# A change to a kernel

A Trainium2 kernel in raw Bass for eight cores. Each change is traced through the code before it is run; then its result is given, and at the end why.

## The inputs

From the reference program:

~~~python
kernel_name = 'mk_prb_d1_jaxref_1024_963ab6'
def setup_inputs(seed: int = 0):
    np.random.seed(seed)
    _w = jnp.asarray
    def _L0_attn_setup():
        import jax, jax.numpy as jnp
        import numpy as np
        D_MODEL = 1024
        N_HEADS = 16
        WINDOW = 128
        N_GLOBAL = 1
        DILATION = 1
        B, T = (2, 2048)
        def _combined_mask(T, window, dilation, n_global):
            rows = jnp.arange(T)[:, None]
            cols = jnp.arange(T)[None, :]
            diff = rows - cols
            local = (cols <= rows) & (diff <= window * dilation) & (diff % dilation == 0)
            g = min(n_global, T)
            glob = (rows < g) | (cols < g)
            return local | glob
        key = jax.random.key(seed)
        ks = jax.random.split(key, 9)
        s = 0.02
        return {'x': jax.random.normal(ks[0], (B, T, D_MODEL), jnp.float32), 'Wq': jax.random.normal(ks[1], (D_MODEL, D_MODEL), jnp.float32) * s, 'bq': jnp.zeros((D_MODEL,), jnp.float32), 'Wk': jax.random.normal(ks[2], (D_MODEL, D_MODEL), jnp.float32) * s, 'bk': jnp.zeros((D_MODEL,), jnp.float32), 'Wv': jax.random.normal(ks[3], (D_MODEL, D_MODEL), jnp.float32) * s, 'bv': jnp.zeros((D_MODEL,), jnp.float32), 'Wo': jax.random.normal(ks[4], (D_MODEL, D_MODEL), jnp.float32) * s, 'bo': jnp.zeros((D_MODEL,), jnp.float32)}
    _L0_attn_in = _L0_attn_setup()
    def _L0_ffn_setup():
        import jax, jax.numpy as jnp
        import numpy as np
        DIM = 1024
        EXPERT_DIM = 2048
        N_EXPERTS = 2
        B, T = (4, 2048)
        key = jax.random.key(seed)
        ks = jax.random.split(key, 10)
        s = 0.02
        return {'x': jax.random.normal(ks[0], (B, T, DIM), dtype=jnp.float32), 'W_router': jax.random.normal(ks[1], (DIM, N_EXPERTS), dtype=jnp.float32) * s, 'router_bias': jnp.zeros((N_EXPERTS,), dtype=jnp.float32), 'Wg': jax.random.normal(ks[2], (N_EXPERTS, DIM, EXPERT_DIM), dtype=jnp.float32) * s, 'Wu': jax.random.normal(ks[3], (N_EXPERTS, DIM, EXPERT_DIM), dtype=jnp.float32) * s, 'Wd': jax.random.normal(ks[4], (N_EXPERTS, EXPERT_DIM, DIM), dtype=jnp.float32) * s, 'Sg': jax.random.normal(ks[5], (DIM, EXPERT_DIM), dtype=jnp.float32) * s, 'Su': jax.random.normal(ks[6], (DIM, EXPERT_DIM), dtype=jnp.float32) * s, 'Sd': jax.random.normal(ks[7], (EXPERT_DIM, DIM), dtype=jnp.float32) * s}
    _L0_ffn_in = _L0_ffn_setup()
    _d = {
        "L0_attn_x": _L0_attn_in["x"],
        "L0_attn_Wq": _L0_attn_in["Wq"],
        "L0_attn_bq": _L0_attn_in["bq"],
        "L0_attn_Wk": _L0_attn_in["Wk"],
        "L0_attn_bk": _L0_attn_in["bk"],
        "L0_attn_Wv": _L0_attn_in["Wv"],
        "L0_attn_bv": _L0_attn_in["bv"],
        "L0_attn_Wo": _L0_attn_in["Wo"],
        "L0_attn_bo": _L0_attn_in["bo"],
        "L0_ffn_W_router": _L0_ffn_in["W_router"],
        "L0_ffn_router_bias": _L0_ffn_in["router_bias"],
        "L0_ffn_Wg": _L0_ffn_in["Wg"],
        "L0_ffn_Wu": _L0_ffn_in["Wu"],
        "L0_ffn_Wd": _L0_ffn_in["Wd"],
        "L0_ffn_Sg": _L0_ffn_in["Sg"],
        "L0_ffn_Su": _L0_ffn_in["Su"],
        "L0_ffn_Sd": _L0_ffn_in["Sd"],
    }
    _x0 = _d["L0_attn_x"]
    _d["L0_attn_x"] = jax.random.normal(jax.random.fold_in(jax.random.key(seed), 1), (8, 2048, 1024), dtype=_x0.dtype)
    del _x0
    return _d
~~~

## The kernel

This version passes the check below. Parts that the changes do not touch are left out, as marked.

~~~python
import numpy as np
import concourse.bass as bass
import concourse.mybir as mybir
from concourse.bass_utils import run_bass_kernel_spmd
F32 = mybir.dt.float32
BF16 = mybir.dt.bfloat16
I32 = mybir.dt.int32
AF = mybir.ActivationFunctionType
ALU = mybir.AluOpType
T = 2048
D = 1024
NH = 16
NP = NH // 2
F = 2048
NE = 2
EPS = 1e-5
# ... lines 17 to 22 stand in the diff
GSLOTS = 256
NS = T + 128
NTS = NS // 128
NJ = 2 * NTS
NZ, NY = 6, 4
LAST_N = 16 * NG - 1
GB = (5, 0, 1, 2)
UB = (6, 3, 4, 7)
DB = (5, 6, 0, 3)
TWO_ONES = 1.0 + 0x3F80 / 2.0 ** 23
class Signal:
    def __init__(self, nc, name, known):
        self.sem = nc.alloc_semaphore(name)
        self.name = name
# ... lines 37 to 39 left out
    def tick(self, *event, by=1):
        self.value += by
        self.now[event] = self.value
        return by
    def at(self, *event):
        if self.known is None:
            return 1
        return self.known[self.name][event]
# ... lines 48 to 82 left out
def emit(nc, known):
    signals = []
    def signal(name):
        signals.append(Signal(nc, name, known))
        return signals[-1]
    def dram(n, sh, dt=F32, kind="ExternalInput"):
        return nc.dram_tensor(n, sh, dt, kind=kind).ap()
    dx = dram("x", [T, D])
    dWqk = dram("Wqk", [NP, 128, 2048])
    dWv = dram("Wv", [2, 128, 4096])
    dWo = dram("Wo", [2, 128, 4096])
    dbv = dram("bv", [1, D])
    dbo = dram("bo", [1, D])
# ... lines 96 to 99 left out
    dcst = dram("cst", [128, 119])
    dtri = dram("tri", [128, 128])
    dmask = dram("mask", [128, 1024])
    dident = dram("ident", [128, 128])
    dout = dram("out", [T, D], F32, "ExternalOutput")
    dxn = dram("xns", [T, D], BF16, "Internal")
# ... lines 106 to 110 left out
    def part(t, lo, shape, dt=None):
        dt = dt or BF16
        n = int(np.prod(shape))
        size = 4 if dt == F32 else 2
        v = t[:, lo // 2:lo // 2 + n * size // 2]
        if dt == F32:
            v = v.bitcast(F32)
        if len(shape) == 2:
            v = v.rearrange("p (a b) -> p a b", a=shape[0])
        elif len(shape) == 3:
            v = v.rearrange("p (a b c) -> p a b c", a=shape[0], b=shape[1])
        return v
    xr = S("xr", [128, 16384], BF16)
    hTr = S("hT", [128, 32768], BF16)
    a0, a1 = S("a0", [128, 8192], BF16), S("a1", [128, 8192], BF16)
    e0, e1 = S("e0", [128, 4096], BF16), S("e1", [128, 4096], BF16)
    e2, e3 = S("e2", [128, 8192], BF16), S("e3", [128, 8192], BF16)
    gur = S("gur", [128, 8192], BF16)
    misc = S("misc", [128, 6144], BF16)
    xnT = part(xr, 0, [8, T])
# ... lines 131 to 138 stand in the diff
    Kp = [part(e2, 4096 * i, [T]) for i in range(2)]
    wqk = [part(e2, 8192 + 4096 * i, [2, 8, 128]) for i in range(2)]
    E0 = [part(e3, 4096 * i, [T]) for i in range(2)]
    V0 = part(e3, 8192, [NP, 2, 128])
    ust = [part(e0, 0, [T], F32), part(e2, 8192, [T], F32)]
    wo = [part(e0, 0, [8, 512]), part(e1, 0, [8, 512])]
# ... lines 145 to 150 stand in the diff
    mask = part(misc, 7168, [2, 512])
    bob = part(misc, 0, [D], F32)
    xst = [part(misc, 4096 + 2048 * i, [512], F32) for i in range(2)]
    sto = [part(misc, 8192 + 2048 * i, [512], F32) for i in range(2)]
    xs7 = part(xr, 0, [7, NS])
    xsl = part(gur, 0, [NS])
    nat = [part(gur, 4608 + 2048 * i, [D]) for i in range(2)]
    hr = [part(hTr, 2 * NS * f, [NS]) for f in range(15)] + [part(a0, 0, [NS])]
    raw = [e0, e2[:, 0:4096]]
    sel = [part(e2, 8192 + 4096 * i, [2048]) for i in range(2)] + [part(e1, 4096 * i, [2048]) for i in range(2)]
    draw = [[e3, a1], [e2, gur]]
    dsel = [[part(gur, 4608, [4096]), part(a0, 4608, [4096])]] + [
        [part(xr, 16384 * i, [4096]), part(xr, 16384 * i + 8192, [4096])] for i in range(2)]
    zrow = [part(misc, 2048 * i, [512], F32) for i in range(NZ)]
    yout = [part(e0, 2048 * i, [512], F32) for i in range(NY)]
    tri = part(e3, 12288, [128])
    onesb = part(e3, 12544, [128])
    padi = part(e3, 13120, [34], F32).bitcast(I32)
    pay = part(e3, 13264, [32], F32).bitcast(I32).rearrange("p (a b) -> p a b", a=16)
    slotf = part(e3, 13392, [2, 16], F32)
    sloti = part(e3, 13520, [16], F32).bitcast(I32)
    h0b = part(e3, 13584, [16])
# ... lines 173 to 180 left out
    ident = S("ident_s", [128, 128], BF16)
    P0 = part(misc, 11264, [16, 32])
    row0 = K0z
    cst = S("cst_s", [128, 119], F32)
    wrs = cst[:, 85:101].rearrange("p (t e) -> p t e", t=8)
    rbs, bqk = cst[:, 101:103], cst[:, 103:119]
    wrd = S("wrd", [128, 8], F32)
    wrHL = S("wrHL", [128, 8, 2], BF16)
    thr = S("thr", [128, 1], F32)
    stat = S("stat", [128, 4, 16], F32)
    dhl = S("dhl", [128, 16, 2], F32)
    rtr = S("rtr", [128, 6, 16], F32)
    kons = S("kons", [128, 1], F32)
    den0 = S("den0", [128, 16], F32)
# ... lines 195 to 208 stand in the diff
    pad_out, slot_out, slot_in = signal("pad_out"), signal("slot_out"), signal("slot_in")
    nat_in = [signal("nat_in0"), signal("nat_in1")]
    raw_in = [signal("raw_in0"), signal("raw_in1")]
    draw_in = [signal("draw_in0"), signal("draw_in1")]
# ... lines 213 to 218 stand in the diff
    fill_mm, fill_act, fill_vec = signal("fill_mm"), signal("fill_act"), signal("fill_vec")
    k0_vec = signal("k0_vec")
    sc_mm, exp_act = signal("sc_mm"), signal("exp_act")
    msk_vec, msk_pool = signal("msk_vec"), signal("msk_pool")
    pv_mm, den_act, nrm_vec = signal("pv_mm"), signal("den_act"), signal("nrm_vec")
    o0_mm, o0_vec = signal("o0_mm"), signal("o0_vec")
    g_mm, g_act = signal("g_mm"), signal("g_act")
    u_mm, u_vec = signal("u_mm"), signal("u_vec")
    d_mm, d_vec = signal("d_mm"), signal("d_vec")
    xb_pool = signal("xb_pool")
    slot_vec = signal("slot_vec")
    xs_mm, xs_act = signal("xs_mm"), signal("xs_act")
    sel_vec, sel_act = signal("sel_vec"), signal("sel_act")
    dsel_act, dsel_vec = signal("dsel_act"), signal("dsel_vec")
    rg_mm, ru_mm, rg_act, ru_vec = signal("rg_mm"), signal("ru_mm"), signal("rg_act"), signal("ru_vec")
    rd_mm, rd_vec = signal("rd_mm"), signal("rd_vec")
# ... lines 235 to 240 left out
    def xs(td, lo, hi):
        return xs7[:, td, lo:hi] if td < 7 else xsl[:, lo:hi]
# ... lines 243 to 247 left out
        return dh, t, dh * NG + t // 2
    def last_tile(d):
        dh, g = divmod(d, NG)
        return NTS * dh + min(2 * g + 1, NTS - 1)
    def down_copy(d):
        return dsel[0] if d == 0 else dsel[1 + d % 2]
    def down_copy_before(d):
        return None if d < 3 else last_tile(d - 2)
    def by_quarter(t):
        return t[:, :].rearrange("p (q c) -> p q c", q=2)
    def v_dst(nt, ih):
        return V[:, nt, 768 * ih:768 * ih + 768].rearrange("p (a b) -> p a b", a=4)
    def tensor_program(pe):
# ... lines 261 to 282 stand in the diff
            if nt == 0:
                pe.wait_ge(set_vec.sem, set_vec.at("wrL"))
            for td in range(8):
                mm = pe.matmul(pb[4][:, 2 * nt:2 * nt + 2], xnT[:, td, 128 * nt:128 * (nt + 1)], wrHL[:, td, :],
                               start=(td == 0), stop=(td == 7))
            mm.then_inc(ln_mm.sem, ln_mm.tick("rt", nt))
        def fill(key, i, last):
            bank = fill_bank(key)
            if i == 0:
                before = BEFORE[key]
                if before is not None:
                    if before[0] in "es":
                        pe.wait_ge(fill_act.sem, fill_act.at(*before))
                    else:
                        pe.wait_ge(fill_vec.sem, fill_vec.at(*before))
            if key[0] in "qk":
                kind, it, n = key
                if i == 0:
                    if kind == "q" and n == 0:
                        pe.wait_ge(wqk_in[it % 2].sem, 16 * (it // 2 + 1))
                    if it == 0:
                        pe.wait_ge(ln_act.sem, ln_act.at("xnT", 4 * n + 3))
                mm = pe.matmul(bank[:], wqk[it % 2][:, 0 if kind == "q" else 1, i, :], xnT[:, i, 512 * n:512 * (n + 1)],
                               start=(i == 0), stop=(i == 7))
# ... lines 307 to 313 stand in the diff
                f, n = key[1:]
                if i == 0 and n == 0:
                    pe.wait_ge(gu_in[f].sem, 16)
                mm = pe.matmul(bank[:], gu[f][:, 1, i, :], xnT[:, i, 512 * n:512 * (n + 1)],
                               start=(i == 0), stop=(i == 7))
            elif key[0] == "e":
                it, c = key[1:]
                lo = 256 if c == 0 else 0
                pe.wait_ge(k0_vec.sem, k0_vec.at("k", it))
                pe.wait_ge(fill_vec.sem, fill_vec.at("q", it, c))
                mm = pe.matmul(bank[:, lo:512], K0z[it % 2][:], Qp[it % 2][:, 512 * c + lo:512 * (c + 1)],
                               start=True, stop=True)
            elif key[0] == "s":
# ... lines 327 to 329 left out
                for kt in range(16):
                    mm = pe.matmul(bank[:, 2 * kt:2 * kt + 2], Kp[it % 2][:, 128 * kt:128 * (kt + 1)],
                                   Q0z[it % 2][:], start=True, stop=True)
            else:
                pe.wait_ge(slot_vec.sem, slot_vec.at("h0b"))
                pe.wait_ge(set_vec.sem, set_vec.at("ones"))
                pe.wait_ge(tri_in.sem, 16)
                pe.matmul(bank[:, 0:16], tri, h0b, start=True, stop=False, skip_group_check=True)
                for nt in range(NT):
                    mm = pe.matmul(bank[:, 1 + nt:17], onesb, h0b[:, nt:nt + 1].broadcast_to([128, 16 - nt]),
                                   start=False, stop=(nt == NT - 1), skip_group_check=True)
            if last:
                mm.then_inc(fill_mm.sem, fill_mm.tick(*key))
        def scores(G):
            it, s = divmod(G, 8)
            if G == 0:
                pe.wait_ge(v_vec.sem, v_vec.at(NT - 1))
# ... lines 347 to 354 left out
            for kt in (2 * s, 2 * s + 1):
                n = 256 if kt < 15 else 128
                for hh in range(2):
                    rows = slice(64 * hh, 64 * hh + 64)
                    mm = pe.matmul(pb[hh][:, 256 * (kt % 2):256 * (kt % 2) + n], Kp[it % 2][rows, 128 * kt:128 * (kt + 1)],
                                   Qp[it % 2][rows, 128 * kt:128 * kt + n], start=True, stop=True)
            mm.then_inc(sc_mm.sem, sc_mm.tick(G))
        def pv(G):
# ... lines 363 to 369 left out
            if G == 8 * 4:
                pe.wait_ge(fill_vec.sem, fill_vec.at("v", NT - 1))
# ... lines 372 to 378 left out
            for hh in range(2):
                mm = pe.matmul(chunk_bank(G)[:, 256 * hh + 128:256 * hh + 256], stationary(2 * s + 1, hh),
                               P[hh][:, 256:384], start=False, stop=(s == 0), skip_group_check=True)
            if s >= 1:
# ... lines 383 to 387 left out
                for hh in range(2):
                    mm = pe.matmul(chunk_bank(G)[:, 256 * hh:256 * hh + 256], V0[:, it, hh, :],
                                   E0[it % 2][:, 256 * s:256 * (s + 1)],
                                   start=False, stop=True, skip_group_check=True)
            mm.then_inc(pv_mm.sem, pv_mm.tick(G))
# ... lines 393 to 399 left out
        for nt in range(NT):
            if nt + 1 < NT:
# ... lines 402 to 416 left out
        def row0_out():
# ... lines 418 to 420 left out
            for half in range(2):
                for kt in range(16):
                    for j in range(4):
                        it = 4 * half + j
                        mm = pe.matmul(pb[7][32 * j:32 * j + 32, 192 * half:192 * half + 192], P0[:, kt, :],
                                       V[:, kt, 192 * it:192 * it + 192], start=(kt == 0), stop=(kt == 15))
            mm.then_inc(o0_mm.sem, o0_mm.tick("out"))
        def row0_transposes():
            pe.wait_ge(o0_vec.sem, o0_vec.at("row"))
            for half in range(2):
                lo = 768 + 128 * half
                mm = pe.transpose(pb[7].bitcast(BF16)[:, lo:lo + 128], row0[half][:], ident[:])
            mm.then_inc(o0_mm.sem, o0_mm.tick("T"))
        def gate(k):
# ... lines 435 to 445 left out
            for td in range(8):
                mm = pe.matmul(pb[GB[k % 4]][:], gu[f % 4][:, 0, td, :], xnT[:, td, 512 * n:512 * (n + 1)],
                               start=(td == 0), stop=(td == 7))
            mm.then_inc(g_mm.sem, g_mm.tick(k))
        def up(k):
# ... lines 451 to 455 left out
            for td in range(8):
                mm = pe.matmul(pb[UB[k % 4]][:], gu[f % 4][:, 1, td, :], xnT[:, td, 512 * n:512 * (n + 1)],
                               start=(td == 0), stop=(td == 7))
            mm.then_inc(u_mm.sem, u_mm.tick(k))
        def down(m):
# ... lines 461 to 479 left out
            for f in range(16):
                mm = pe.matmul(bank[:], hT[:, f, 128 * nt:128 * (nt + 1)], wd[dh][:, f, :],
                               start=False, stop=(f == 15))
            mm.then_inc(d_mm.sem, d_mm.tick(m))
        def gathered_transposes(t):
# ... lines 485 to 490 left out
            for td in range(8):
                mm = pe.transpose(tile[:, 128 * td:128 * (td + 1)], nat[t % 2][:, 128 * td:128 * (td + 1)], ident[:])
            mm.then_inc(xs_mm.sem, xs_mm.tick(t))
        def routed_up(n):
# ... lines 495 to 508 left out
            for td in range(8):
                mm = pe.matmul(pb[GB[n % 4]][:, 0:width], wts[:, 0, td, :], xs(td, cols.start, cols.stop),
                               start=(td == 0), stop=(td == 7))
            mm.then_inc(rg_mm.sem, rg_mm.tick(n))
# ... lines 513 to 518 left out
            for td in range(8):
                mm = pe.matmul(pb[UB[n % 4]][:, 0:width], wts[:, 1, td, :], xs(td, cols.start, cols.stop),
                               start=(td == 0), stop=(td == 7))
            mm.then_inc(ru_mm.sem, ru_mm.tick(n))
        def routed_down(j):
# ... lines 524 to 538 left out
            for f in range(16):
                w = down_copy(d)[f // 8][:, 512 * (f % 8):512 * (f % 8) + 512]
                mm = pe.matmul(bank[:], hr[f][:, 128 * t:128 * (t + 1)], w, start=(f == 0), stop=(f == 15))
            mm.then_inc(rd_mm.sem, rd_mm.tick(j))
# ... lines 543 to 554 left out
        for n in range(16 * NG):
            routed_up(n)
        for j in range(NJ):
            routed_down(j)
    def vector_program(v):
        v.memset(onesb, 1.0).then_inc(set_vec.sem, set_vec.tick("ones"))
        v.memset(kons[:], EPS).then_inc(set_vec.sem, set_vec.tick("kons"))
        def router_weights():
            v.wait_ge(cst_in.sem, 16)
            v.tensor_sub(thr[:], rbs[:, 1:2], rbs[:, 0:1]).then_inc(set_vec.sem, set_vec.tick("thr"))
            v.tensor_sub(wrd[:], wrs[:, :, 0], wrs[:, :, 1]).then_inc(set_vec.sem, set_vec.tick("wrd"))
            v.wait_ge(set_vec.sem, set_vec.at("wrd"))
            v.tensor_copy(wrHL[:, :, 0], wrd[:]).then_inc(set_vec.sem, set_vec.tick("wrH"))
            v.wait_ge(set_vec.sem, set_vec.at("wrH"))
# ... lines 569 to 579 stand in the diff
            st = stat[:, nt % 4, :]
            v.wait_ge(ln_vec.sem, ln_vec.at("var", nt))
            v.wait_ge(ln_act.sem, ln_act.at("rstd", nt))
            v.scalar_tensor_tensor(out=st[:, 15:16], in0=st[:, 12:13], scalar=-1.0, in1=st[:, 14:15],
                                   op0=ALU.mult, op1=ALU.mult).then_inc(ln_vec.sem, ln_vec.tick("shift", nt))
        def v_evac(nt, ih, bank):
            return v.tensor_tensor(v_dst(nt, ih).rearrange("p a (b c) -> p a b c", b=3)[:, :, 0:3:2, :],
                                   bank.rearrange("p (a b c) -> p a b c", a=4, b=2),
                                   bvb[:, 512 * ih:512 * (ih + 1)].rearrange("p (a b c) -> p a b c", a=4, b=2),
                                   ALU.add)
        def slots(key):
            v.wait_ge(fill_mm.sem, fill_mm.at(*key))
            v.wait_ge(slot_vec.sem, slot_vec.at("top"))
            v.tensor_add(slotf[:, 1, :], slotf[:, 0, :], fill_bank(key)[:, 0:16]).then_inc(slot_vec.sem, slot_vec.tick("f"))
# ... lines 594 to 597 left out
            v.tensor_scalar(out=cut[:, 0:8], in0=cst[:, 16:24], scalar1=n0, scalar2=256.0,
# ... lines 599 to 606 left out
            v.tensor_scalar(out=gsel[:, 0:8], in0=cst[:, 77:85], scalar1=l0, scalar2=2048.0,
# ... lines 608 to 622 left out
        def fill_evac(key):
# ... lines 624 to 639 left out
            elif key[0] == "k":
                it, n = key[1:]
                v.wait_ge(fill_mm.sem, fill_mm.at(*key))
                v.tensor_scalar(out=Kp[it % 2][:, 512 * n:512 * (n + 1)], in0=fill_bank(key)[:],
                                scalar1=bqk[:, 8 + it:9 + it], scalar2=None, op0=ALU.add).then_inc(
                    fill_vec.sem, fill_vec.tick(*key))
                if n == 0:
                    v.wait_ge(fill_vec.sem, fill_vec.at(*key))
                    if it < 2:
                        v.wait_ge(set_pool.sem, set_pool.at("K0z"))
                    for hh in range(2):
                        rows = slice(64 * hh, 64 * hh + 64)
                        k0_op = v.tensor_copy(K0z[it % 2][rows, hh:hh + 1], Kp[it % 2][rows, 0:1])
# ... lines 653 to 658 stand in the diff
                v.wait_ge(fill_mm.sem, fill_mm.at(*key))
                v.tensor_copy(ust[f][:, 512 * n:512 * (n + 1)], fill_bank(key)[:]).then_inc(
                    fill_vec.sem, fill_vec.tick(*key))
            elif key[0] == "r":
                slots(key)
# ... lines 664 to 688 stand in the diff
            rt_vec.sem, rt_vec.tick("dhl"))
        v.wait_ge(rt_vec.sem, rt_vec.at("dhl"))
        v.tensor_add(rtr[:, 0, :], dhl[:, :, 0], dhl[:, :, 1]).then_inc(rt_vec.sem, rt_vec.tick("delta"))
        def router():
            v.wait_ge(rt_vec.sem, rt_vec.at("delta"))
            v.tensor_scalar(out=rtr[:, 3, :], in0=rtr[:, 0, :], scalar1=thr[:, 0:1], scalar2=None,
                            op0=ALU.is_ge).then_inc(rt_vec.sem, rt_vec.tick("h0"))
            v.wait_ge(rt_act.sem, rt_act.at("e"))
            v.tensor_scalar_add(rtr[:, 1, :], rtr[:, 1, :], 1.0).then_inc(rt_vec.sem, rt_vec.tick("e1"))
            v.wait_ge(rt_vec.sem, rt_vec.at("e1"))
            v.reciprocal(rtr[:, 2, :], rtr[:, 1, :]).then_inc(rt_vec.sem, rt_vec.tick("s0"))
            v.wait_ge(rt_vec.sem, rt_vec.at("s0"))
            for e in range(NE):
# ... lines 702 to 720 left out
            v.tensor_copy(pay[:, :, 0], cst[:, 25:41]).then_inc(slot_vec.sem, slot_vec.tick("pay"))
            v.tensor_mul(slotf[:, 0, :], rtr[:, 3, :], cst[:, 0:16]).then_inc(slot_vec.sem, slot_vec.tick("top"))
# ... lines 723 to 726 left out
            for dh in range(2):
                v.tensor_scalar(out=row2[:, dh, :], in0=tok[:], scalar1=2.0, scalar2=float(dh),
                                op0=ALU.mult, op1=ALU.add).then_inc(slot_vec.sem, slot_vec.tick("row2", dh))
        def mask_mul(i):
            n = 512 if i % 16 < 14 else 384
            v.wait_ge(exp_act.sem, exp_act.at(i))
            if i == 0:
                v.wait_ge(mask_in.sem, 16)
            P = pt[i % NPT]
            v.tensor_mul(P[:, 0:n], P[:, 0:n], mask[:, 0 if i % 16 == 0 else 1, 0:n]).then_inc(
                msk_vec.sem, msk_vec.tick(i))
        def normalize(c):
            it, cc = divmod(c, 8)
# ... lines 740 to 745 stand in the diff
        for G in range(NDS):
            mask_mul(2 * G)
            for half in range(2):
                for key, i, last in STEPS[G][half]:
                    if last:
                        fill_evac(key)
            if G >= 1:
                normalize(G - 1)
            if G == 10:
                router()
            if G == 45:
                slot_rows()
        normalize(NDS - 1)
        def row0_out():
# ... lines 760 to 762 left out
            for half in range(2):
                heads = pb[7][:, 192 * half:192 * half + 192].rearrange("p (a b) -> p a b", a=3)[:, 0:3:2, :]
                row = v.tensor_scalar(out=row0[half].rearrange("p (a b) -> p a b", a=2), in0=heads,
                                      scalar1=den0[:, half:half + 1], scalar2=None, op0=ALU.mult)
            row.then_inc(o0_vec.sem, o0_vec.tick("row"))
        def row0_columns():
            v.wait_ge(o0_mm.sem, o0_mm.at("T"))
            for half in range(2):
                for hh in range(2):
                    rows = slice(64 * hh, 64 * hh + 64)
                    lo = 768 + 136 * half + hh
                    column = v.tensor_copy(aTh[half][rows, :, 0], pb[7].bitcast(BF16)[rows, lo:lo + 103:34])
# ... lines 775 to 850 left out
            if j == last_tile(d) and 1 <= d and d + 2 < 2 * NG and (d + 2) % NG < NG - 1:
                down_select(d + 2)
            y_evac(j)
    def scalar_program(s):
        def rstd(nt):
            st = stat[:, nt % 4, :]
            s.wait_ge(ln_vec.sem, ln_vec.at("var", nt))
            if nt == 0:
                s.wait_ge(set_vec.sem, set_vec.at("kons"))
            s.activation(st[:, 14:15], st[:, 13:14], AF.Ln, bias=kons[:, 0:1], scale=1.0).then_inc(
                ln_act.sem, ln_act.tick("ln", nt))
            s.wait_ge(ln_act.sem, ln_act.at("ln", nt))
            s.activation(st[:, 14:15], st[:, 14:15], AF.Exp, scale=-0.5).then_inc(ln_act.sem, ln_act.tick("rstd", nt))
# ... lines 864 to 873 stand in the diff
            s.copy(xnT[:, :, 128 * nt:128 * (nt + 1)], pbT[nt % 2].rearrange("p (t c) -> p t c", t=8)).then_inc(
                ln_act.sem, ln_act.tick("xnT", nt))
        def fill_evac(key):
            if key[0] == "e":
                it, c = key[1:]
                lo = 256 if c == 0 else 0
                s.wait_ge(fill_mm.sem, fill_mm.at(*key))
                if it < 2 and c == 0:
                    s.wait_ge(set_pool.sem, set_pool.at("E0", it))
                s.activation(E0[it % 2][0:2, 512 * c + lo:512 * (c + 1)], fill_bank(key)[0:2, lo:512],
                             AF.Exp, scale=0.125).then_inc(fill_act.sem, fill_act.tick(*key))
            elif key[0] == "s":
                it = key[1]
                s.wait_ge(fill_mm.sem, fill_mm.at(*key))
                if it == 0:
# ... lines 889 to 909 stand in the diff
            if c >= 2:
                s.wait_ge(nrm_vec.sem, nrm_vec.at(c - 2))
            s.activation(lnd[c % 2][0:64, :], bank[64:128, 0:256], AF.Ln)
            s.activation(lnd[c % 2][64:128, :], bank[0:64, 256:512], AF.Ln).then_inc(den_act.sem, den_act.tick("ln", c))
            s.wait_ge(den_act.sem, den_act.at("ln", c))
            s.activation(rec[c % 2], lnd[c % 2][:], AF.Exp, scale=-1.0).then_inc(den_act.sem, den_act.tick("rec", c))
        def exp(i):
            n = 512 if i % 16 < 14 else 384
            s.wait_ge(sc_mm.sem, sc_mm.at(i // 2))
            s.activation(pt[i % NPT][:, 0:n], pb[i % 2][:, 0:n], AF.Exp, scale=0.125).then_inc(
                exp_act.sem, exp_act.tick(i))
        for G in range(NDS):
            exp(2 * G)
# ... lines 923 to 931 left out
            if G == 9:
                s.wait_ge(rt_vec.sem, rt_vec.at("delta"))
                s.activation(rtr[:, 1, :], rtr[:, 0, :], AF.Exp, scale=-1.0).then_inc(rt_act.sem, rt_act.tick("e"))
# ... lines 935 to 964 left out
            f, cols = rn(n)
            s.wait_ge(rg_mm.sem, rg_mm.at(n))
            s.activation(hr[f][:, cols], pb[GB[n % 4]][:, 0:cols.stop - cols.start], AF.Silu).then_inc(
                rg_act.sem, rg_act.tick(n))
            if n % NG == NG - 4:
                select(n + 3)
            if n == LAST_N - 8:
                down_select(0)
        for d in range(1, 2 * NG):
            down_select(d)
    def gpsimd_program(g):
        def load_wqk(it):
            if it >= 2:
# ... lines 978 to 987 stand in the diff
            v_set = g.memset(vones[:, nt, 1:3 * NP:3, :], TWO_ONES)
            if nt == 0:
                for i in range(2):
                    g.memset(Q0z[i][:], 0.0)
                g.memset(P0.rearrange("p a b -> p (a b)"), 1.0).then_inc(set_pool.sem, set_pool.tick("P0"))
                g.memset(K0z[0][:], 0.0)
                g.memset(K0z[1][:], 0.0).then_inc(set_pool.sem, set_pool.tick("K0z"))
            if nt == 9:
                load_wqk(1)
# ... lines 997 to 1007 stand in the diff
        g.memset(V0.rearrange("p a b c -> p (a b c)"), 0.0).then_inc(set_pool.sem, set_pool.tick("V0"))
        def mask_mul(i):
            n = 512 if i % 16 < 14 else 384
            g.wait_ge(exp_act.sem, exp_act.at(i))
            P = pt[i % NPT]
            g.tensor_mul(P[:, 0:n], P[:, 0:n], mask[:, 0 if i % 16 == 1 else 1, 0:n]).then_inc(
                msk_pool.sem, msk_pool.tick(i))
        def load_gu(f):
            if f >= 6:
                g.wait_ge(u_mm.sem, u_mm.at(4 * (f - 4) + 3))
            elif f >= 4:
                g.wait_ge(g_mm.sem, g_mm.at(4 * (f - 4) + 3))
            g.dma_start(out=gu[f % 4].rearrange("p a t d -> p (a t d)"), in_=dGUs[f]).then_inc(gu_in[f % 4].sem, 16)
# ... lines 1021 to 1026 left out
        def gather(t):
# ... lines 1028 to 1031 left out
            g.indirect_dma_start(nat[t % 2], None, dxn, bass.IndirectOffsetOnAxis(ap=tok[:, t:t + 1], axis=0),
# ... lines 1033 to 1040 left out
        def load_draw(dh, piece):
            half, q = divmod(piece, 4)
# ... lines 1043 to 1048 left out
            g.dma_start(out=draw[dh][half][:, 2048 * q:2048 * q + 2048],
                        in_=dDr[dh, half, :, 2048 * q:2048 * q + 2048]).then_inc(draw_in[dh].sem, 16)
        def fetch_z(j):
            dh, t, d = rj(j)
            if j >= NZ:
                g.wait_ge(rd_vec.sem, rd_vec.at(j - NZ))
            g.indirect_dma_start(zrow[j % NZ], None, dz, bass.IndirectOffsetOnAxis(ap=row2[:, dh, t:t + 1], axis=0),
                                 bounds_check=last_row, oob_is_err=False).then_inc(zrow_in[j % NZ].sem, 16)
        def store_y(j):
            dh, t, d = rj(j)
            g.wait_ge(rd_vec.sem, rd_vec.at(j))
            g.indirect_dma_start(out_rows, bass.IndirectOffsetOnAxis(ap=row2[:, dh, t:t + 1], axis=0), yout[j % NY],
                                 None, bounds_check=last_row, oob_is_err=False).then_inc(y_out[j % NY].sem, 16)
        g.wait_ge(mask_in.sem, 16)
        for i in range(NST):
            if i % 16 == 2 and i < 16 * 6:
                load_wqk(i // 16 + 2)
# ... lines 1066 to 1071 stand in the diff
                mask_mul(i)
            if i == 44:
                g.wait_ge(slot_vec.sem, slot_vec.at("i"))
                g.wait_ge(slot_vec.sem, slot_vec.at("pay"))
                g.wait_ge(pad_out.sem, 16)
            if 44 <= i < 76 and i % 2 == 0:
                place((i - 44) // 2)
        g.wait_ge(u_vec.sem, u_vec.at(7))
        g.wait_ge(pv_mm.sem, pv_mm.at(8 * NP - 1))
        for dh in range(2):
            g.dma_start(out=wo[dh].rearrange("p t d -> p (t d)"), in_=dWo[dh]).then_inc(wo_in.sem, 16)
        for f in range(4, 16):
            load_gu(f)
            if f == 6:
# ... lines 1086 to 1089 left out
        for i in range(4):
            g.wait_ge(xn_out[i].sem, 64)
        for m in range(32):
            if m == 0:
                g.wait_ge(bo_in.sem, 16)
# ... lines 1095 to 1109 left out
            fetch_z(j)
        for f in range(4, 16):
            load_raw(f)
            if f < 12:
                load_draw(0, f - 4)
        for piece in range(4):
            load_draw(1, piece)
        for j in range(NJ):
            store_y(j)
            if j + NZ < NJ:
                fetch_z(j + NZ)
            if j == last_tile(0):
                for piece in range(4, 8):
                    load_draw(1, piece)
# ... lines 1124 to 1139 stand in the diff
        row = V[0:1, 0, :].rearrange("p (a b) -> p a b", a=NP)
        def key0_rows(ih):
            for hh in range(2):
                sy.dma_start(out=V0[hh:hh + 1, 4 * ih:4 * ih + 4, hh, :],
                             in_=row[:, 4 * ih:4 * ih + 4, 64 * hh:64 * hh + 128]).then_inc(v0_in[ih].sem, 16)
        sy.wait_ge(v_vec.sem, v_vec.at(0))
        key0_rows(0)
        sy.wait_ge(fill_vec.sem, fill_vec.at("v", 0))
        key0_rows(1)
        sy.wait_ge(slot_out.sem, 256)
        sy.dma_start(out=slt[:], in_=dslot.rearrange("(s p) c -> p s c", p=128)).then_inc(slot_in.sem, 16)
        sy.wait_ge(nrm_vec.sem, nrm_vec.at(8 * NP - 1))
        sy.dma_start(out=bob, in_=dbo.broadcast_to([128, D])).then_inc(bo_in.sem, 16)
        def load_x(m):
            dh, nt = divmod(m, 16)
            if m >= 2:
                sy.wait_ge(d_vec.sem, d_vec.at(m - 2))
            sy.dma_start(out=xst[m % 2], in_=dx[128 * nt:128 * (nt + 1), 512 * dh:512 * (dh + 1)]).then_inc(
# ... lines 1158 to 1160 left out
        for m in range(32):
            dh, nt = divmod(m, 16)
            sy.wait_ge(d_vec.sem, d_vec.at(m))
            sy.dma_start(out=dz.rearrange("(t a) d -> t a d", a=2)[128 * nt:128 * (nt + 1), dh, :],
# ... lines 1165 to 1179 left out
def kernel(L0_attn_x, L0_attn_Wq, L0_attn_bq, L0_attn_Wk, L0_attn_bk, L0_attn_Wv,
# ... lines 1181 to 1200 left out
    t = 128 * np.arange(NT)[None, :] + p
    pad = np.tile(np.array([[2.0 * T, 0.0]], np.float32), (128, NTS))
    groups = GSLOTS * np.arange(9)[None, :]
    cst = np.zeros((128, 119), np.float32)
    cst[:, 0:16], cst[:, 16:24], cst[:, 25:41], cst[:, 41:75] = T - 1 - t, groups[:, 1:] - 127, t, pad
    cst[:, 77:85] = groups[:, :8]
    cst[:, 85:101] = rows(L0_ffn_W_router).transpose(1, 0, 2).reshape(128, 16)
    cst[:, 101:103] = arr(L0_ffn_router_bias, (1, NE))
    cst[:, 103:111], cst[:, 111:119] = arr(L0_attn_bq).reshape(8, 128).T, arr(L0_attn_bk).reshape(8, 128).T
    com = {
        "Wqk": arr(np.stack([by_pair(L0_attn_Wq), by_pair(L0_attn_Wk)], axis=2), (NP, 128, 2048)),
        "Wv": by_half(arr(L0_attn_Wv).T), "Wo": by_half(arr(L0_attn_Wo).T),
        "bv": arr(L0_attn_bv, (1, D)), "bo": arr(L0_attn_bo, (1, D)),
# ... lines 1214 to 1216 left out
        "cst": cst, "tri": (p < np.arange(128)[None, :]).astype(np.float32),
        "mask": _masks(), "ident": np.eye(128, dtype=np.float32),
# ... lines 1219 to 1223 left out
~~~

## The check

Each version is built for the chip and then run in the instruction-level simulator with its race detector on. The run must end, and the outputs must be finite and agree with the reference within bounds. A version can fail by a data race, a semaphore race, a deadlock, NaN or inf, wrong values, a read of memory that it has not written, or a refusal by the build. The simulator fills memory that was never written with NaN and refuses most reads of bytes that still belong to an earlier tile.

## Change 1, to the kernel above

~~~diff
--- before.py
+++ after.py
@@ -17,6 +17,7 @@
 NT = T // 128
 VR = 192 * NP
 NPT = 4
+NX = 5
 NST = 16 * NP
 NDS = 8 * NP
 NG = 9
@@ -131,8 +132,10 @@
     aTh = [part(a0, 0, [4, T]), part(a1, 0, [4, T])]
     wv = [part(a1, 8192 * ih, [8, 512]) for ih in range(2)]
     hT = part(hTr, 0, [16, T])
-    stx = [part(hTr, 4096 * i, [D], F32) for i in range(3)] + [part(e3, 0, [D], F32)]
-    xnb = [part(hTr, 12288 + 2048 * i, [D]) for i in range(2)] + [part(e3, 4096 + 2048 * i, [D]) for i in range(2)]
+    stx = [part(hTr, 4096 * i, [D], F32) for i in range(3)] + [part(e3, 4096 * i, [D], F32) for i in range(2)]
+    xnb = [part(a0, 2048 * i, [D]) for i in range(8)] + [part(gur, 4096 + 2048 * i, [D]) for i in range(6)] + [
+        part(hTr, 12288 + 2048 * i, [D]) for i in range(2)]
+    wvf = [part(a1, 8192 + 4096 * i, [1024], F32) for i in range(2)] + [part(e1, 4096 * i, [1024], F32) for i in range(2)]
     V = part(hTr, 16384, [NT, VR])
     vones = part(hTr, 16384, [NT * VR // 2], F32).rearrange("p (k a b) -> p k a b", k=NT, a=3 * NP)
     Qp = [part(e0, 0, [T]), part(e1, 0, [T])]
@@ -145,6 +148,7 @@
     wd = [part(e2, 0, [16, 512]), part(e3, 0, [16, 512])]
     gu = [part(gur, 4096 * i, [2, 8, 128]) for i in range(4)]
     bvb = part(gur, 0, [D], F32)
+    identf = part(misc, 5120, [128], F32)
     pt = [part(misc, 1024 * i, [512]) for i in range(NPT)]
     rec = [part(misc, 5120 + 1024 * i, [256], F32) for i in range(2)]
     lnd = [part(misc, 9216 + 1024 * i, [256], F32) for i in range(2)]
@@ -195,14 +199,14 @@
     pb = [nc.alloc_psum_tensor(f"pb{i}", [128, 512], F32).ap() for i in range(8)]
     pbT = [pb[3].bitcast(BF16), pb[7].bitcast(BF16)]
     ident_in, mask_in = signal("ident_in"), signal("mask_in")
-    x_in = [signal(f"x_in{i}") for i in range(4)]
-    wv_in = [signal(f"wv_in{i}") for i in range(3)]
+    x_in = [signal(f"x_in{i}") for i in range(NX)]
+    wvf_in, wv_in = [signal(f"wvf_in{i}") for i in range(4)], signal("wv_in")
     wqk_in = [signal(f"wqk_in{i}") for i in range(2)]
     v0_in = [signal("v0_in0"), signal("v0_in1")]
     gu_in = [signal(f"gu_in{i}") for i in range(4)]
     wo_in = signal("wo_in")
     wd_in = [signal(f"wd_in{i}") for i in range(2)]
-    bv_in, bo_in = signal("bv_in"), signal("bo_in")
+    bv_in, bo_in = [signal("bv_in0"), signal("bv_in1")], signal("bo_in")
     xr_in = [signal("xr_in0"), signal("xr_in1")]
     z_out = [signal("z_out0"), signal("z_out1")]
     cst_in, tri_in, xn_out = signal("cst_in"), signal("tri_in"), [signal(f"xn_out{i}") for i in range(4)]
@@ -213,6 +217,7 @@
     zrow_in = [signal(f"zrow_in{i}") for i in range(NZ)]
     y_out = [signal(f"y_out{i}") for i in range(NY)]
     set_pool, set_vec = signal("set_pool"), signal("set_vec")
+    wv_pool = signal("wv_pool")
     ln_vec, ln_act, ln_mm = signal("ln_vec"), signal("ln_act"), signal("ln_mm")
     v_mm, v_vec = signal("v_mm"), signal("v_vec")
     rt_vec, rt_act = signal("rt_vec"), signal("rt_act")
@@ -261,22 +266,20 @@
         def transposes(nt):
             pe.wait_ge(ln_act.sem, ln_act.at("xn", nt))
             if nt == 0:
-                pe.wait_ge(ident_in.sem, 16)
+                pe.wait_ge(set_vec.sem, set_vec.at("ident"))
             if nt >= 2:
                 pe.wait_ge(ln_act.sem, ln_act.at("xnT", nt - 2))
             for td in range(8):
-                mm = pe.transpose(pbT[nt % 2][:, 128 * td:128 * (td + 1)], xnb[nt % 4][:, 128 * td:128 * (td + 1)],
+                mm = pe.transpose(pbT[nt % 2][:, 128 * td:128 * (td + 1)], xnb[nt][:, 128 * td:128 * (td + 1)],
                                   ident[:])
             mm.then_inc(ln_mm.sem, ln_mm.tick("xnT", nt))
         def first_v(nt):
             pe.wait_ge(ln_act.sem, ln_act.at("xnT", nt))
-            if nt == 0:
-                pe.wait_ge(wv_in[0].sem, 16)
             if nt >= 3:
                 pe.wait_ge(v_vec.sem, v_vec.at(nt - 3))
             for td in range(8):
-                if nt == 0 and td == 4:
-                    pe.wait_ge(wv_in[2].sem, 16)
+                if nt == 0 and td % 2 == 0:
+                    pe.wait_ge(wv_pool.sem, wv_pool.at(td // 2))
                 mm = pe.matmul(pb[nt % 3][:], xnT[:, td, 128 * nt:128 * (nt + 1)], wv[0][:, td, :],
                                start=(td == 0), stop=(td == 7))
             mm.then_inc(v_mm.sem, v_mm.tick(nt))
@@ -307,7 +310,7 @@
             elif key[0] == "v":
                 nt = key[1]
                 if nt == 0 and i == 0:
-                    pe.wait_ge(wv_in[1].sem, 16)
+                    pe.wait_ge(wv_in.sem, 16)
                 mm = pe.matmul(bank[:], xnT[:, i, 128 * nt:128 * (nt + 1)], wv[1][:, i, :],
                                start=(i == 0), stop=(i == 7))
             elif key[0] == "u":
@@ -569,11 +572,11 @@
             v.tensor_sub(wrHL[:, :, 1], wrd[:], wrHL[:, :, 0]).then_inc(set_vec.sem, set_vec.tick("wrL"))
         def stats(nt):
             st = stat[:, nt % 4, :]
-            v.wait_ge(x_in[nt % 4].sem, 16 * (nt // 4 + 1))
+            v.wait_ge(x_in[nt % NX].sem, 16 * (nt // NX + 1))
             if nt >= 4:
                 v.wait_ge(ln_act.sem, ln_act.at("xn", nt - 4))
-            v.bn_stats(st[:, 0:6], stx[nt % 4][:, 0:512])
-            v.bn_stats(st[:, 6:12], stx[nt % 4][:, 512:1024]).then_inc(ln_vec.sem, ln_vec.tick("bn", nt))
+            v.bn_stats(st[:, 0:6], stx[nt % NX][:, 0:512])
+            v.bn_stats(st[:, 6:12], stx[nt % NX][:, 512:1024]).then_inc(ln_vec.sem, ln_vec.tick("bn", nt))
             v.wait_ge(ln_vec.sem, ln_vec.at("bn", nt))
             v.bn_aggr(st[:, 12:14], st[:, 0:12]).then_inc(ln_vec.sem, ln_vec.tick("var", nt))
         def shift(nt):
@@ -653,6 +656,8 @@
                     k0_op.then_inc(k0_vec.sem, k0_vec.tick("k", it))
             elif key[0] == "v":
                 v.wait_ge(fill_mm.sem, fill_mm.at(*key))
+                if key[1] == 0:
+                    v.wait_ge(bv_in[1].sem, 16)
                 v_evac(key[1], 1, fill_bank(key)).then_inc(fill_vec.sem, fill_vec.tick(*key))
             elif key[0] == "u":
                 f, n = key[1:]
@@ -664,25 +669,31 @@
         def first_v_evac(nt):
             v.wait_ge(v_mm.sem, v_mm.at(nt))
             if nt == 0:
-                v.wait_ge(bv_in.sem, 16)
+                v.wait_ge(bv_in[0].sem, 16)
             v_evac(nt, 0, pb[nt % 3]).then_inc(v_vec.sem, v_vec.tick(nt))
+        def first_qk_evac(nt):
             if nt % 4 == 3:
                 fill_evac(("q", 0, nt // 4))
                 fill_evac(("k", 0, nt // 4))
+        router_weights()
+        v.wait_ge(ident_in.sem, 16)
+        v.tensor_copy(ident[:], identf).then_inc(set_vec.sem, set_vec.tick("ident"))
         stats(0)
         shift(0)
         stats(1)
         shift(1)
-        router_weights()
         stats(2)
         for nt in range(NT):
-            if nt + 3 < NT:
-                stats(nt + 3)
             if nt + 2 < NT:
                 shift(nt + 2)
             if nt >= 1:
                 first_v_evac(nt - 1)
+            if nt + 3 < NT:
+                stats(nt + 3)
+            if nt >= 1:
+                first_qk_evac(nt - 1)
         first_v_evac(NT - 1)
+        first_qk_evac(NT - 1)
         v.tensor_copy(padi, cst[:, 41:75]).then_inc(set_vec.sem, set_vec.tick("padi"))
         v.wait_ge(ln_mm.sem, ln_mm.at("rt", NT - 1))
         v.tensor_copy(dhl[:], pb[4][:, 0:32].rearrange("p (a b) -> p a b", a=16)).then_inc(
@@ -740,6 +751,9 @@
             bank = chunk_bank(c)
             R = rec[c % 2]
             v.wait_ge(den_act.sem, den_act.at("rec", c))
+            if c == 0:
+                v.wait_ge(xn_out[0].sem, 64)
+                v.wait_ge(xn_out[1].sem, 64)
             v.tensor_mul(aTh[it // 4][0:64, it % 4, 256 * cc:256 * (cc + 1)], bank[0:64, 0:256], R[0:64, :])
             v.tensor_mul(aTh[it // 4][64:128, it % 4, 256 * cc:256 * (cc + 1)], bank[64:128, 256:512], R[64:128, :]).then_inc(
                 nrm_vec.sem, nrm_vec.tick(c))
@@ -864,10 +878,7 @@
         def apply(nt):
             st = stat[:, nt % 4, :]
             s.wait_ge(ln_vec.sem, ln_vec.at("shift", nt))
-            if nt >= 4:
-                s.wait_ge(ln_mm.sem, ln_mm.at("xnT", nt - 4))
-                s.wait_ge(xn_out[nt % 4].sem, 16 * (nt // 4))
-            s.activation(xnb[nt % 4], stx[nt % 4], AF.Identity, bias=st[:, 15:16], scale=st[:, 14:15]).then_inc(
+            s.activation(xnb[nt], stx[nt % NX], AF.Identity, bias=st[:, 15:16], scale=st[:, 14:15]).then_inc(
                 ln_act.sem, ln_act.tick("xn", nt))
         def xnt_evac(nt):
             s.wait_ge(ln_mm.sem, ln_mm.at("xnT", nt))
@@ -889,21 +900,22 @@
                     s.wait_ge(set_pool.sem, set_pool.at("P0"))
                 s.activation(P0[:, :, 2 * it:2 * it + 2], fill_bank(key)[:, 0:32].rearrange("p (a b) -> p a b", a=16),
                              AF.Exp, scale=0.125).then_inc(fill_act.sem, fill_act.tick(*key))
-        s.dma_start(out=cst[:], in_=dcst).then_inc(cst_in.sem, 16)
         s.wait_ge(set_vec.sem, set_vec.at("kons"))
         s.activation(lnd[0][:, 0:1], kons[:, 0:1], AF.Ln)
         rstd(0)
         apply(0)
-        s.dma_start(out=bvb, in_=dbv.broadcast_to([128, D])).then_inc(bv_in.sem, 16)
+        s.dma_start(out=bvb[:, 0:512], in_=dbv[:, 0:512].broadcast_to([128, 512])).then_inc(bv_in[0].sem, 16)
         rstd(1)
         apply(1)
         rstd(2)
         for nt in range(NT):
             xnt_evac(nt)
+            if nt + 2 < NT:
+                apply(nt + 2)
             if nt + 3 < NT:
                 rstd(nt + 3)
-            if nt + 2 < NT:
-                apply(nt + 2)
+            if nt == 12:
+                s.dma_start(out=bvb[:, 512:1024], in_=dbv[:, 512:1024].broadcast_to([128, 512])).then_inc(bv_in[1].sem, 16)
         def den_rec(c):
             bank = chunk_bank(c)
             s.wait_ge(pv_mm.sem, pv_mm.at(c))
@@ -978,10 +990,10 @@
                 g.wait_ge(fill_mm.sem, fill_mm.at("k", it - 2, 3))
             g.dma_start(out=wqk[it % 2].rearrange("p a t d -> p (a t d)"), in_=dWqk[it]).then_inc(
                 wqk_in[it % 2].sem, 16)
-        g.dma_start(out=ident[:], in_=dident).then_inc(ident_in.sem, 16)
-        for half in range(2):
-            g.dma_start(out=wv[0].rearrange("p t d -> p (t d)")[:, 2048 * half:2048 * half + 2048],
-                        in_=dWv[0, :, 2048 * half:2048 * half + 2048]).then_inc(wv_in[2 * half].sem, 16)
+        for i in range(4):
+            g.wait_ge(wvf_in[i].sem, 16)
+            g.tensor_copy(wv[0][:, 2 * i:2 * i + 2, :], wvf[i].rearrange("p (t d) -> p t d", t=2)).then_inc(
+                wv_pool.sem, wv_pool.tick(i))
         load_wqk(0)
         for nt in range(NT):
             g.wait_ge(ln_act.sem, ln_act.at("xn", nt))
@@ -997,11 +1009,10 @@
             if nt == 11:
                 g.dma_start(out=mask.rearrange("p a b -> p (a b)"), in_=dmask).then_inc(mask_in.sem, 16)
             if nt == 13:
-                g.dma_start(out=wv[1].rearrange("p t d -> p (t d)"), in_=dWv[1]).then_inc(wv_in[1].sem, 16)
+                g.wait_ge(wv_pool.sem, wv_pool.at(3))
+                g.dma_start(out=wv[1].rearrange("p t d -> p (t d)"), in_=dWv[1]).then_inc(wv_in.sem, 16)
         v_set.then_inc(set_pool.sem, set_pool.tick("V"))
-        g.wait_ge(ln_mm.sem, ln_mm.at("xnT", NT - 1))
-        for i in range(4):
-            g.wait_ge(xn_out[i].sem, 64)
+        g.wait_ge(ln_act.sem, ln_act.at("xn", NT - 1))
         for i in range(2):
             g.memset(E0[i], 0.0).then_inc(set_pool.sem, set_pool.tick("E0", i))
         g.dma_start(out=tri, in_=dtri).then_inc(tri_in.sem, 16)
@@ -1066,6 +1077,8 @@
             if i % 16 == 4 and i >= 16 * 5 and i < 16 * 7:
                 if i // 16 == 5:
                     g.wait_ge(fill_vec.sem, fill_vec.at("v", NT - 1))
+                    g.wait_ge(xn_out[2].sem, 64)
+                    g.wait_ge(xn_out[3].sem, 64)
                 load_gu(2 * (i // 16 - 5))
                 load_gu(2 * (i // 16 - 5) + 1)
             if on_pool(i):
@@ -1124,16 +1137,21 @@
         for i in range(NY):
             g.wait_ge(y_out[i].sem, 16 * len(range(i, NJ, NY)))
     def sync_program(sy):
-        sy.dma_start(out=stx[0], in_=dx[0:128, :]).then_inc(x_in[0].sem, 16)
-        def keep_xn(nt):
+        def load_tile(nt):
+            if nt >= NX:
+                sy.wait_ge(ln_act.sem, ln_act.at("xn", nt - NX))
+            sy.dma_start(out=stx[nt % NX], in_=dx[128 * nt:128 * (nt + 1), :]).then_inc(x_in[nt % NX].sem, 16)
+        sy.dma_start(out=cst[:], in_=dcst).then_inc(cst_in.sem, 16)
+        sy.dma_start(out=identf, in_=dident).then_inc(ident_in.sem, 16)
+        load_tile(0)
+        load_tile(1)
+        for i in range(4):
+            sy.dma_start(out=wvf[i], in_=dWv[0, :, 1024 * i:1024 * i + 1024]).then_inc(wvf_in[i].sem, 16)
+        for nt in range(2, NT):
+            load_tile(nt)
+        for nt in range(NT):
             sy.wait_ge(ln_act.sem, ln_act.at("xn", nt))
-            sy.dma_start(out=dxn[128 * nt:128 * (nt + 1), :], in_=xnb[nt % 4]).then_inc(xn_out[nt % 4].sem, 16)
-        for nt in range(1, NT):
-            if nt >= 4:
-                keep_xn(nt - 4)
-            sy.dma_start(out=stx[nt % 4], in_=dx[128 * nt:128 * (nt + 1), :]).then_inc(x_in[nt % 4].sem, 16)
-        for nt in range(NT - 4, NT):
-            keep_xn(nt)
+            sy.dma_start(out=dxn[128 * nt:128 * (nt + 1), :], in_=xnb[nt]).then_inc(xn_out[nt // 4].sem, 16)
         sy.wait_ge(set_vec.sem, set_vec.at("padi"))
         sy.dma_start(out=dslot.rearrange("(p s) c -> p (s c)", p=128), in_=padi).then_inc(pad_out.sem, 16)
         sy.wait_ge(set_pool.sem, set_pool.at("V0"))
~~~

### Trace

1. Hunks in order.
- `NX = 5`: constant for the x staging ring.
- Buffers: `stx` becomes five 4096-byte slots (three in hTr, two in e3). `xnb` becomes sixteen 2048-byte slots in a0, gur and hTr. `wvf` is four f32 staging pieces in a1 and e1, and `identf` lies in misc.
- Signals: `x_in` has 5; `wvf_in` (4), `wv_in` (single), `bv_in` (2) and `wv_pool` are new or reshaped.
- Tensor: the ident wait moves to `set_vec`; `xnb[nt]`; four `wv_pool` waits in `first_v(0)`.
- Vector: `stats` uses NX, a `bv_in[1]` wait, `router_weights` and an ident cast come first, the loop is reordered, and `normalize(0)` waits on `xn_out[0..1]`.
- Scalar: `apply` loses two waits, `apply`/`rstd` are swapped, bvb is loaded in halves, and cst leaves the queue.
- GpSimd: four casts into `wv[0]`, fewer waits before the `E0` memset, and `xn_out[2..3]` before `load_gu(0)`.
- Sync: cst, ident, x and Wv loads, then sixteen xn stores.

2. Byte map. hTr: `stx[0..2]` is 0..12288, `xnb[14..15]` is 12288..16384, and V starts at 16384. e3: `stx[3..4]` is 0..8192, and V0 starts at 8192. a0 holds 16384 bytes, exactly `xnb[0..7]`. gur: bvb is 0..4096 and `xnb[8..13]` is 4096..16384. The list has 8+6+2 = 16 entries, so `xnb[15]` is in range. a1: `wv[0]` is 0..8192 and `wvf[0..1]` is 8192..16384. e1 holds 8192 bytes, exactly `wvf[2..3]`. `identf` is misc 5120..5632, inside `rec[0]`. No two buffers alive together in the prologue overlap.

3. Can an x tile be overwritten while it is read? `load_tile(5)` waits for `ln_act.at("xn", 0)`. `apply(0)` waits for shift 0, which waits for var 0, which follows both `bn_stats`. Both readers are done. `stats(5)` uses slot 0 and waits for 16*(5//5+1) = 32; `stats(15)` waits for 64, the fourth load into slot 0. The second DMA on `x_in[0]` is issued only after the first count was consumed, so increments of two transfers never mix.

4. `apply` dropped `ln_mm.at("xnT", nt - 4)` and the `xn_out` wait. They guarded a ring of four; with sixteen slots each is written once in the prologue. The duty therefore moves to later users of a0, gur and hTr, taken in steps 5 to 7.

5. a0: `normalize(0)` is the first printed writer of `aTh[0]`. Stores for nt 0..3 count on `xn_out[0]` and 4..7 on `xn_out[1]`, both awaited at 64, which is the full sum of four DMAs. The Trainium skill's DMA page says a partial count proves nothing; 64 here is the total, so all four have finished reading. The PE's transposes of those tiles precede `pv(0)` on its in-order queue, and `den_act` follows `pv_mm`.

6. gur: `load_gu(0)` runs at i = 84, behind `fill_vec.at("v", NT - 1)`, `xn_out[2]` and `xn_out[3]` at 64. The last "v" evacuation comes after every read of bvb, and its matmul comes after the transposes. Tiles 8..15 are covered by the two counts. i = 100 inherits this from the same engine.

7. hTr 12288..16384 becomes `hT` row f = 3. Any gate or up product needs a `gu` tile loaded at or after i = 84, hence after `xn_out[3]`; the path runs `gu_in`, PE, `g_mm`/`u_mm`. The exact hT write lines are left out, but they consume those matmuls. `stx[0..2]` readers finished with xn 15, earlier still.

8. The E0 memset covers e3 0..8192, now `stx[3]` and `stx[4]`. `g.wait_ge(ln_act.sem, ln_act.at("xn", NT - 1))` follows the last `apply`, and with it every `bn_stats`. Nothing of xnb is left in e3, so the removed `xnT` and `xn_out` waits protect nothing there.

9. Weights. Each `wvf` load is f32 to f32 from sync, so no cast on a hardware queue. Piece i covers columns 1024i..1024i+1023, that is td 2i and 2i+1 of 512, which matches `wv[0][:, 2 * i:2 * i + 2, :]`. The cast is a GpSimd SBUF copy with equal shapes. The PE at td 0, 2, 4, 6 waits for piece 0, 1, 2, 3: values 1 to 4.

10. Does the `wv[1]` DMA overwrite `wvf[0..1]` early? At nt == 13 GpSimd waits `wv_pool.at(3)`, the completion of its own last copy, so the reads are over. For e1, `Qp[1]` is written for it = 1 after a `fill_mm` that the PE issues past all four `wv_pool` waits. Both reuses are ordered.

11. Ident: sync loads f32, vector waits `ident_in` at 16, casts into `ident`, and the PE waits for the tick before its first transpose. Does `rec[0]` hit `identf`? `den_rec(0)` waits on `pv_mm`, behind the PE's ident wait, so the cast has finished. The warm-up Ln writes `lnd[0]` at 9216, elsewhere.

12. bvb halves: scalar loads 0:512 before the loop and 512:1024 at nt 12. `first_v_evac(0)` waits for the first; the "v" key 0 waits for the second. `v_evac(.., 1, ..)` reads only 512:1024.

13. Could the reordering deadlock? Prologue: vector's cst and ident waits depend only on sync's unconditional DMAs. Scalar supplies rstd 0, 1, 2, with xn 0 and 1. Trip 0: scalar `xnt_evac(0)`, `apply(2)`, which needs shift 2 (vector trip 0, from rstd 2), then `rstd(3)`, which needs var 3, after that shift. Trip 1: vector shift 3, then `first_v_evac(0)` needing xnT 0 and the Wv casts, then `stats(4)`; scalar's `rstd(4)` waits for that. The PE may put `transposes(1)` first; xn 1 is from the prologue.

14. Middle trip 4: vector does shift 6 (rstd 6 from scalar trip 3), v evac 3, stats 7, then q and k of n = 0. Those need xnT 3 from scalar trip 3, not rstd 7. Scalar trip 4 needs var 7, ahead of the q/k evacuation. Last: vector trip 15 does v evac 14 and the tail drains 15 and q/k of n = 3; scalar's trip 15 has only xnT 15. The PE loop lines 402 to 416 are left out; the printed `nt + 1` guard fits one-tile lookahead. No cycle appears.

15. The stat ring of four: `stats(nt+3)` waits `xn` of nt-1, which scalar issued in trip nt-3. `rstd(nt+3)` now follows `apply(nt+2)`, in another slot. `shift(nt-1)` read its slot before xn nt-1. The ring is intact.

16. cst moves from scalar's queue to sync's; the first printed reader waits `cst_in` at 16. Sync's stores follow its loads, the last of which waits for xn 10, so the xn stores come late but nothing in the prologue needs them. The gather still sits behind all four `xn_out` at 64. Semaphores grow by five net; no SBUF is allocated.

17. Weighing: no fault found. The riskiest new access is `normalize(0)` writing a0 over tiles still being stored, closed by `v.wait_ge(xn_out[1].sem, 64)` and its twin; next is `load_gu` over gur, closed by the `xn_out[2..3]` waits. What remains open is an unseen user of a0, e1 or gur in the omitted lines. The forecast is a pass.

Verdict before the run: it passes the check (chance of passing: 89 in 100).

### Result

The version passed the check. It also gave the right result on a Trainium2 chip.

## Why change 1 passed

A near version failed with a data race:

~~~text
RaceCondition: Single-core race (core 0)
WRITE(misc) without proper synchronization with prior op WRITE(misc) which is Activation instruction #1, but this WRITE is only synchronized with Activation instructions through #0. The current op is SDMA packets on HWDGE queue of SP (qSPDynamicHW) engines 0,1,2,3,4,5,6,7,8,9,10,11,12,13,14,15 (#1 on engine 0).
Prior Instruction I-10353 : ACT Activation out=[dt.float32@misc_set+2304:[[3072, 128], [1, 1]]] in=[dt.float32@kons_set:[[1, 128], [1, 1]], 0, 1, 0] func=ActivationFunctionType.Ln 
[cut]
~~~

From that version to this one:

~~~diff
--- before.py
+++ after.py
@@ -149,5 +149,5 @@
     gu = [part(gur, 4096 * i, [2, 8, 128]) for i in range(4)]
     bvb = part(gur, 0, [D], F32)
-    identf = part(misc, 9216, [128], F32)
+    identf = part(misc, 5120, [128], F32)
     pt = [part(misc, 1024 * i, [512]) for i in range(NPT)]
     rec = [part(misc, 5120 + 1024 * i, [256], F32) for i in range(2)]
~~~

The easiest place to break is the new staging buffer `identf` inside the shared `misc` tile. Sync issues `sy.dma_start(out=identf, in_=dident)` second on its queue, with no wait. Its bytes must therefore have no other access that is unordered with the load.

Scalar's warm-up `s.activation(lnd[0][:, 0:1], kons[:, 0:1], AF.Ln)` waits only for `kons`, and `lnd[0]` starts at byte 9216. `identf = part(misc, 5120, [128], F32)` covers 5120 to 5632, inside `rec[0]`. The first printed writer there is `den_rec(0)`, behind `pv_mm`. The PE reaches that product only after its wait for `set_vec.at("ident")`, so the load and the vector cast are over.

The near version put `identf` at 9216. The message names both sides: `misc_set+2304` in float32 elements is byte 9216, the prior op is the `Ln` from `kons_set`, and the current one is a DMA of the SP queue that writes `misc`; the ident load is the only printed sync load into `misc` with no wait before it. The differing line is the sole cause. The rule, that two writes of the same bytes need an order, comes from the message. The warm-up itself stands in the kernel before the change, where `dident` went straight to `ident` and touched no `misc` bytes.

The trace in hindsight. The forecast was right. Step 11 decided it: it asks whether `rec[0]` meets `identf`, closes it through `pv_mm` and the PE's ident wait, and notes the warm-up `Ln` at 9216 as elsewhere, the very pair in the near run. Step 17 ranks other accesses as riskier, but the close was already made.

Recounted: five more semaphores, `stats(15)` at 64, and i = 84 and 100 for `load_gu`.

Steps 7, 10 and 14 rest partly on left-out lines (the hT writers, the `Qp` evacuation, the PE loop). The pass shows no race or deadlock from those lines in the simulator; the chip run separately shows a right result.

To carry over. When a change stages a load with no wait in a reused scratch tile, list every instruction that touches those bytes from the first one on each engine, one-column warm-up writes included, and find the wait that orders each against the load.
